# Interleaving the value projection and the next batch's x transposes in a shared PSUM bank, with rescaled semaphore counts

A Trainium2 kernel in raw Bass, reviewed for correctness before it was run.

## The reference

~~~python
import numpy as np
import jax
import jax.numpy as jnp
def _softmax(x, axis=-1):
    return jax.nn.softmax(x, axis=axis)
def _gelu(x):
    return jax.nn.gelu(x, approximate=True)
def _silu(x):
    return jax.nn.silu(x)
def _sigmoid(x):
    return jax.nn.sigmoid(x)
def _layernorm(x, axis=-1, eps=1e-05):
    m = jnp.mean(x, axis=axis, keepdims=True)
    v = jnp.var(x, axis=axis, keepdims=True)
    return (x - m) / jnp.sqrt(v + eps)
def _scatter_add(tgt, idx, src, axis=0):
    return tgt.at[idx].add(src)
def _segment_sum(src, seg, n):
    return jax.ops.segment_sum(src, seg, n)
kernel_name = 'mk_seq_preln_d1_jaxref_r4_85e362'
def setup_inputs(seed: int=0):
    np.random.seed(seed)
    _w = jnp.asarray
    def _L0_attn_setup():
        import jax, jax.numpy as jnp
        import numpy as np
        B, S, D, H = (2, 512, 256, 16)
        HD = D // H
        key = jax.random.key(seed)
        ks = jax.random.split(key, 5)
        return {'x': jax.random.normal(ks[0], (B, S, D), dtype=jnp.float32), 'qkv_w': jax.random.normal(ks[1], (3 * D, D), dtype=jnp.float32) * (1.0 / np.sqrt(D)), 'qkv_b': jax.random.normal(ks[2], (3 * D,), dtype=jnp.float32) * 0.02, 'proj_w': jax.random.normal(ks[3], (D, D), dtype=jnp.float32) * (1.0 / np.sqrt(D)), 'proj_b': jax.random.normal(ks[4], (D,), dtype=jnp.float32) * 0.02}
    _L0_attn_in = _L0_attn_setup()
    def _L0_ffn_setup():
        import jax, jax.numpy as jnp
        import numpy as np
        FP8_MAX = 448.0
        key = jax.random.key(seed)
        k_x, k_w, k_b = jax.random.split(key, 3)
        B, S, IN, OUT = (4, 2048, 256, 256)
        x = jax.random.normal(k_x, (B, S, IN), dtype=jnp.float32)
        w_fp32 = jax.random.normal(k_w, (OUT, IN), dtype=jnp.float32)
        weight_fp8 = w_fp32.astype(jnp.float8_e4m3fn).astype(jnp.float32)
        bias = jax.random.normal(k_b, (OUT,), dtype=jnp.float32)
        input_scale = jnp.ones((1,), dtype=jnp.float32)
        weight_scale = jnp.ones((1,), dtype=jnp.float32)
        return {'x': x, 'weight_fp8': weight_fp8, 'bias': bias, 'input_scale': input_scale, 'weight_scale': weight_scale}
    _L0_ffn_in = _L0_ffn_setup()
    _d = {'L0_attn_x': _L0_attn_in['x'], 'L0_attn_qkv_w': _L0_attn_in['qkv_w'], 'L0_attn_qkv_b': _L0_attn_in['qkv_b'], 'L0_attn_proj_w': _L0_attn_in['proj_w'], 'L0_attn_proj_b': _L0_attn_in['proj_b'], 'L0_ffn_weight_fp8': _L0_ffn_in['weight_fp8'], 'L0_ffn_bias': _L0_ffn_in['bias'], 'L0_ffn_input_scale': _L0_ffn_in['input_scale'], 'L0_ffn_weight_scale': _L0_ffn_in['weight_scale']}
    _x0 = _d['L0_attn_x']
    _d['L0_attn_x'] = jax.random.normal(jax.random.fold_in(jax.random.key(seed), 1), (16, 512, 256), dtype=_x0.dtype)
    del _x0
    return _d
def reference(L0_attn_x, L0_attn_qkv_w, L0_attn_qkv_b, L0_attn_proj_w, L0_attn_proj_b, L0_ffn_weight_fp8, L0_ffn_bias, L0_ffn_input_scale, L0_ffn_weight_scale):
    def _L0_attn_ref(x, qkv_w, qkv_b, proj_w, proj_b):
        import jax, jax.numpy as jnp
        import numpy as np
        B, S, D, H = (2, 512, 256, 16)
        HD = D // H
        b, s, d = x.shape
        qkv = jnp.einsum('bsd,ed->bse', x, qkv_w) + qkv_b
        qkv = qkv.reshape(b, s, 3, H, HD)
        q = jnp.transpose(qkv[:, :, 0], (0, 2, 1, 3))
        k = jnp.transpose(qkv[:, :, 1], (0, 2, 1, 3))
        v = jnp.transpose(qkv[:, :, 2], (0, 2, 1, 3))
        scale = 1.0 / jnp.sqrt(jnp.asarray(HD, dtype=x.dtype))
        scores = jnp.einsum('bhqe,bhke->bhqk', q, k) * scale
        attn = jax.nn.softmax(scores, axis=-1)
        out = jnp.einsum('bhqk,bhke->bhqe', attn, v)
        out = jnp.transpose(out, (0, 2, 1, 3)).reshape(b, s, d)
        out = jnp.einsum('bsd,ed->bse', out, proj_w) + proj_b
        return out
    def _L0_ffn_ref(x, weight_fp8, bias, input_scale, weight_scale):
        import jax, jax.numpy as jnp
        import numpy as np
        FP8_MAX = 448.0
        x_q = jnp.clip(x / input_scale, -FP8_MAX, FP8_MAX)
        x_dq = x_q.astype(jnp.float8_e4m3fn).astype(x.dtype) * input_scale
        w_dq = weight_fp8 * weight_scale
        out = jnp.einsum('bsi,oi->bso', x_dq, w_dq) + bias
        return out
    x = L0_attn_x
    x = x + _L0_attn_ref(_layernorm(x, axis=-1), L0_attn_qkv_w, L0_attn_qkv_b, L0_attn_proj_w, L0_attn_proj_b)
    x = x + _L0_ffn_ref(_layernorm(x, axis=-1), L0_ffn_weight_fp8, L0_ffn_bias, L0_ffn_input_scale, L0_ffn_weight_scale)
    return x
_drawn_inputs = setup_inputs
def setup_inputs(seed=0):
    import zlib
    import numpy as np
    out = dict(_drawn_inputs(seed))
    spreads = {}
    factors = {}
    for name, (base, spread) in spreads.items():
        noise = np.random.default_rng([zlib.crc32(name.encode()), seed]).standard_normal(out[name].shape)
        drawn = base * np.exp(spread * noise) if base else spread * noise
        out[name] = jnp.asarray(drawn.astype(out[name].dtype))
    for name, factor in factors.items():
        out[name] = (out[name] * factor).astype(out[name].dtype)
    return out
~~~

## The kernel before

This version passed the check below.

Parts that the change does not touch are left out, as marked.

~~~python
from contextlib import ExitStack
import concourse.bass as bass
from concourse import mybir
F32 = mybir.dt.float32
BF16 = mybir.dt.bfloat16
F32R = mybir.dt.float32r
U32 = mybir.dt.uint32
ALU = mybir.AluOpType
ACT = mybir.ActivationFunctionType
AX_X = mybir.AxisListType.X
P = 128
B, S, D, H = 16, 512, 256, 16
HD = D // H
SCALE = float(HD) ** -0.5
EPS = 1e-5
NJ = S // P
NC = D // P
HT = P // HD
NT = H // HT
Q_PARTS = [0, 0, 1]
K_PARTS = [0, 1, 0]
PAIRS = [(0, 0), (0, 1), (1, 0)]
FIRST_PAIRS = [(0, 0), (1, 0), (0, 1)]
KR = HD * len(Q_PARTS)
NM = 2
KM = KR + NM
HALF = P // 2
NS = HT // 2
VW = 32
# ... lines 30 to 32 left out
EXPONENT = 0x7F800000
STEPS = 32
UNITS = STEPS // 4
NSLOT = B + 3
LAST_HQ = 10
LAST_LINEAR = (12, 14)
LAST_ROUND = 8
LAST_SLOT = NSLOT - 2
FILL_STEPS = range(3, 12)
LAST_PIECES = ((0, 2), (2, 3), (3, 4))
HALF_STEPS = STEPS // 2
QUARTER = STEPS // 4
NQ = 4
PROJECT_QK = (4, 6, 8, 10)
PROJECT_QK_REST = 12
TRANSPOSE_HQ = 14
LINEAR = (16, 18)
PROJECT_V = (20, 22)
TRANSPOSE_X = (24, 26)
TRANSPOSE_X1 = (0, 2)
PROJECT_OUT = ((28, 30), (0, 2))
TRANSPOSE_MAX = (8, 16, 24, 0)
OUT_BLOCKS = (27, 3, 11, 19)
OUT_BACK = (6, 21)
COPY_OT = (8, 23)
LN1_SUM = (7, 12, 13, 15)
LN1_END = 17
LN2_SUM = (31, 31, 3, 4)
LN2_END = 5
POWER_OF_TWO = 8
ROUNDING_CONSTANT = 9
WARM_FIRST = 3
def block_kernel(nc, x, qkv_wT, qk_bT, v_bT, proj_wT, proj_b, lin_wT, lin_b, in_scale, w_scale, eye, out):
    x_d = x.rearrange("b (p j) d -> b p j d", j=NJ)
    out_d = out.rearrange("b (p j) d -> b p j d", j=NJ)
    with ExitStack() as ctx:
        def sb(name, shape, dt=F32):
            return ctx.enter_context(nc.sbuf_tensor(name, shape, dt))
        def ps(name, shape):
            return ctx.enter_context(nc.psum_tensor(name, shape, F32))
        def sem(name):
            return ctx.enter_context(nc.semaphore(name))
# ... lines 75 to 198 left out
        def copy_first(eng, dst, n, picks, r, half):
            for g in range(2):
                rows = slice(HALF * g + HD * r, HALF * g + HD * (r + 1))
                source = HALF * half + 2 * HD * g
                eng.dma_start(dst[0][rows, 2 * half:2 * half + 2, :].bitcast(F32),
                              parts[source:source + 2 * HD, n, picks[r], :]).then_inc(first_stack[half], 16)
        def bias_column(b, n):
            column = 2 * NT + n if b == 0 and n < 2 else (n % 2) * NT + n // 2
# ... lines 207 to 219 left out
        def _(sp):
            sp.dma_start(xin[0][:], x_d[0]).then_inc(x_in[0], 16)
            sp.dma_start(wqkv, qkv_wT.rearrange("(c p) e -> p c e", p=P)).then_inc(w_in, 16)
            sp.dma_start(ident[:], eye).then_inc(ident_in, 16)
            sp.dma_start(b_qk[:], qk_bT).then_inc(ident_in, 16)
            for dst, src in ((wproj, proj_wT.rearrange("(c p) e -> p c e", p=P)), (b_v[:], v_bT),
# ... lines 226 to 233 left out
            def load(b, par):
                if past(b - 1):
                    sp.wait_ge(xn_ready, b - 1)
                settled()
                sp.dma_start(xin[par][:], x_d[bass.ds(b, 1)].rearrange("a p j d -> (a p) j d")).then_inc(x_in[par], 16)
# ... lines 239 to 268 left out
            def first_slot():
                sp.wait_ge(ones, 1)
                for par in range(2):
                    for g in range(2):
# ... lines 273 to 275 left out
                for half in range(2):
                    sp.wait_ge(whole_ready, 1)
                    for r in (0, 1):
                        copy_first(sp, qs, 0, Q_PARTS, r, half)
# ... lines 280 to 314 left out
            def finish(b):
                for n, (low, high) in enumerate(LAST_PIECES):
                    sp.wait_ge(y_ready, 2 * b + n + 1)
                    sp.dma_start(out_d[b, :, low:high, :], h[:, low:high, :]).then_inc(stored[low // 2], 16)
            load(1, 1)
            run_slots(sp, slot, finish)
            sp.wait_ge(stored[0], 16 * B)
            sp.wait_ge(stored[1], 16 * (B + 1))
        @block.tensor
        def _(pe):
            bank_user = [None, 0, 0]
            def take_bank(name, n, b):
                last, m, before = bank_user
                if last in ("transpose_x", "project_qk", "project_v"):
                    reader, value = {"transpose_x": (xnT_ready, 2 * before), "project_qk": (whole_ready, 4 * before),
                                     "project_v": (v_ready, 2 * before)}[last]
                    pe.wait_ge(reader, value + m + 1)
                elif last == "project_out":
                    pe.wait_ge(h_ready, 2 * before + m + 1)
                elif last == "transpose_hq":
                    pe.wait_ge(hqT_ready, before + 1)
                elif last == "linear":
                    pe.wait_ge(y_ready, 2 * before + m + 1)
                bank_user[:] = [name, n, b]
            def transpose_x(u, c):
                first = u == 0
                bank = ps_t[:, c, :] if first else ps_m[:]
                if not first:
                    take_bank("transpose_x", c, u)
                pe.wait_ge(xn_ready, u + 1)
                for j in range(NJ):
                    last = nc.tensor.transpose(bank[:, j * P:(j + 1) * P], xn[:, j, c * P:(c + 1) * P], ident[:])
                last.then_inc(xt_done, 1)
            def project_qk(u, n, rest=False):
                bank = ps_m[:]
                if not rest:
                    take_bank("project_qk", n, u)
                if n == 0:
                    pe.wait_ge(xnT_low, 2 * u + 2)
                first = (n % 2) * D + (n // 2) * P
                products = [(pw, px, c) for pw, px in PAIRS for c in range(NC)]
                if n == 3:
                    products = products[3:] if rest else products[:3]
                for m, (pw, px, c) in enumerate(products):
                    last = nc.tensor.matmul(bank, wqkv_p[:, pw, c, first:first + P], xnT_p[:, px, c, :],
                                            start=(m == 0 and not rest), stop=(m == 2 and rest) or m == 5)
                if n < 3 or rest:
                    last.then_inc(qk_done, 1)
            def project_first(n):
                first = (n % 2) * D + (n // 2) * P
                bank = ps_s[:, n // 2, n % 2, :]
                if n == 2:
                    pe.wait_ge(wv_ready, 2)
                for m, (pw, px) in enumerate(FIRST_PAIRS):
                    for c in range(NC):
                        if n == 0:
                            if m == 0:
                                pe.wait_ge(wqkv_ready, 4)
                                pe.wait_ge(xnT_ready, c + 1)
                            if m == 1:
                                pe.wait_ge(w_low, 4)
                            if m == 2:
                                pe.wait_ge(xnT_low, c + 1)
                        columns = w_first[:, pw, n, c, :] if n < 2 else wqkv_p[:, pw, c, first:first + P]
                        last = nc.tensor.matmul(bank, columns, xnT_p[:, px, c, :],
                                                start=(m == 0 and c == 0), stop=(m == 2 and c == NC - 1))
                last.then_inc(qk_done, 1)
            def first_slot():
                pe.wait_ge(ones, 2)
                for i in range(WARM_FIRST):
                    nc.tensor.matmul(ps_m[:], vt[0][:, 0, 0:P // VW, :], vt[0][:, 1], start=True, stop=True)
                pe.wait_ge(ident_in, 32)
                for c in range(NC):
                    transpose_x(0, c)
                for n in range(2 * NT):
                    project_first(n)
                bias()
                for half in range(2):
                    project_v(0, half)
            def project_v(b, half):
                bank = ps_t[:, half, :] if b == 0 else ps_m[:]
                if b > 0:
                    take_bank("project_v", half, b)
                for j in range(2):
                    tok = slice((2 * half + j) * P, (2 * half + j + 1) * P)
                    for m, (pw, px) in enumerate(PAIRS):
                        for c in range(NC):
                            last = nc.tensor.matmul(bank[:, j * D:(j + 1) * D], xnT_p[:, px, c, tok],
                                                    wqkv_p[:, pw, c, 2 * D:3 * D],
                                                    start=(m == 0 and c == 0), stop=(m == 2 and c == NC - 1))
                last.then_inc(v_done, 1)
            def transpose_max(b, r):
                pe.wait_ge(max_done, STEPS * b + (r + 1) * QUARTER)
                nc.tensor.transpose(ps_s[0:2 * QUARTER, 1, 0, 0:P], mx[:, r].rearrange("p g c -> p (g c)"),
                                    ident[:]).then_inc(mt_done, 1)
            def project_out(b, half, j, bank=None):
                if bank is None:
                    if j == 0:
                        take_bank("project_out", half, b)
                    bank = ps_m[:]
                if j == 0 and b == 0:
                    pe.wait_ge(const_p, 6)
                if half == 0 and j == 0:
                    pe.wait_ge(oT_low, NT * b + NT)
                tok = slice((2 * half + j) * P, (2 * half + j + 1) * P)
                for m, (pw, px) in enumerate(PAIRS):
                    for t in range(NT):
                        last = nc.tensor.matmul(bank[:, j * D:(j + 1) * D], oT_p[:, px, t, tok],
                                                wproj_p[:, pw, t, :],
                                                start=(m == 0 and t == 0), stop=(m == 2 and t == NT - 1))
                if j == 1:
                    last.then_inc(proj_done, 1)
            def transpose_hq(b):
                take_bank("transpose_hq", 0, b)
                if b == 0:
                    pe.wait_ge(const_p, 6)
# ... lines 431 to 436 left out
                last.then_inc(xq_done, 1)
            def linear(b, half, bank=None):
                if b == 0:
                    pe.wait_ge(const_p, 6)
                if bank is None:
                    take_bank("linear", half, b)
                    bank = ps_m[:]
                    if half == 0:
                        pe.wait_ge(hqT_ready, b + 1)
                for j in range(2):
                    tok = slice((2 * half + j) * P, (2 * half + j + 1) * P)
                    for c in range(NC):
                        for part in range(2):
                            last = nc.tensor.matmul(bank[:, j * D:(j + 1) * D], hqT[:, c, tok], wlin_p[:, part, c, :],
                                                    start=(c == 0 and part == 0),
                                                    stop=(c == NC - 1 and part == 1))
                last.then_inc(lin_done, 1)
            def scores_t(b, par, s, g):
                n, w = s // 4, s % 4
                t, odd, kp = n // 4, n // 2 % 2, n % 2
                slot = NS * t + 2 * odd + w % 2
                if s % QUARTER == 0 and g == 0:
                    pe.wait_ge(rows_in[s // QUARTER], 64 * b + 64)
                    if b == 0:
                        pe.wait_ge(ks_ones, 4 * 16)
                    if b == 0 and s == 0:
                        pe.wait_ge(v_ready, 2)
                if past(2 * STEPS * b + 2 * s + g - 1):
                    pe.wait_ge(exp_done, 2 * STEPS * b + 2 * s + g - 1)
                keys = slice((2 * kp + w // 2) * P, (2 * kp + w // 2 + 1) * P)
                rows = slice(HALF * g, HALF * g + KM)
                nc.tensor.matmul(ps_t[:, g, :], ks[par][rows, slot, keys], qs[par][rows, slot, :],
                                 start=True, stop=True).then_inc(st_done, 1)
            def scores(b, par, s, g, first, last):
                t, slot = s // (STEPS // 2), s // NJ
                if first:
                    if b == 0 and s in (0, STEPS // 4):
                        pe.wait_ge(first_stack[s // (STEPS // 4)], 192)
                    elif s in (0, STEPS // 2):
                        pe.wait_ge(stacked[t][par], stack_count(b, t))
                    if b == 0 and s == 1:
# ... lines 478 to 480 left out
                    if s % QUARTER == 1 and past(STEPS * b + s - QUARTER):
                        pe.wait_ge(nmax_split, 8 * b + 2 * (s // QUARTER))
                queries = slice(s % NJ * P, (s % NJ + 1) * P)
                rows = slice(HALF * g, HALF * g + KR)
                done = nc.tensor.matmul(ps_s[:, s % 2, g, :], qs[par][rows, slot, queries],
                                        ks[par][rows, slot, :], start=True, stop=True)
                if last:
                    done.then_inc(s_done, 1)
            def values(b, par, n, a):
                t, odd, kp = n // 4, n // 2 % 2, n % 2
                if a == 0:
                    if n == 0:
                        pe.wait_ge(v_ready, 2 * b + 2)
                    early = 2 if b == B - 1 and n == UNITS - 1 else 0
                    pe.wait_ge(exp_done, 2 * (STEPS * b + 4 * n + 4 - early))
                    if kp == 0:
                        if past(4 * b + n // 2):
                            pe.wait_ge(ot_ready, 4 * b + n // 2)
                if a == 1 and b == B - 1 and n == UNITS - 1:
                    pe.wait_ge(exp_done, 2 * (STEPS * b + 4 * n + 4))
                for i in range(4):
                    head = HT * t + NS * (i // 2) + 2 * odd + i % 2
                    last = nc.tensor.matmul(ps_o[32 * i:32 * i + VW, :], vt[par][:, 2 * kp + a, head, :],
                                            pt[n % 2][:, i, a, :], start=(kp == 0 and a == 0),
                                            stop=(kp == 1 and a == 1))
                if a == 1:
                    last.then_inc(pv_done, 1)
            def slot(u, par, present):
# ... lines 509 to 511 left out
                for s in range(STEPS):
                    bt, st = (u - 2, s + HALF_STEPS) if s < HALF_STEPS else (u - 1, s - HALF_STEPS)
                    if 0 <= bt < B:
                        scores_t(bt, bt % 2, st, 0)
# ... lines 516 to 523 left out
                    if s in TRANSPOSE_MAX[:3] and present(1):
                        transpose_max(u - 1, TRANSPOSE_MAX.index(s))
                    if s in PROJECT_OUT[1] and present(3):
                        project_out(u - 3, 1, PROJECT_OUT[1].index(s))
                    if u == 1 and s in TRANSPOSE_X1:
                        transpose_x(1, TRANSPOSE_X1.index(s))
                    if s in PROJECT_QK and present(0):
                        project_qk(u, PROJECT_QK.index(s))
                    if s == PROJECT_QK_REST and present(0):
                        project_qk(u, 3, rest=True)
                    steps_hq, steps_linear = (LAST_HQ, LAST_LINEAR) if u == LAST_SLOT else (TRANSPOSE_HQ, LINEAR)
                    if s == steps_hq and present(3):
                        transpose_hq(u - 3)
                    if s in steps_linear and present(3):
                        linear(u - 3, steps_linear.index(s))
                    if s in PROJECT_V and present(0):
                        project_v(u, PROJECT_V.index(s))
                    if s in TRANSPOSE_X and u > 0 and present(-1):
                        transpose_x(u + 1, TRANSPOSE_X.index(s))
                    if s in PROJECT_OUT[0] and present(2, B - 1):
                        project_out(u - 2, 0, PROJECT_OUT[0].index(s))
                    if u == LAST_SLOT and s in FILL_STEPS:
                        for i in range(2 - s % 2):
                            nc.tensor.matmul(ps_s[:, 0, i, :], wqkv_p[:, 0, 0, 0:P], wqkv_p[:, 0, 0, 0:S],
                                             start=True, stop=True)
                    if s % 2:
                        n, a = st // 4 - 1, s // 2 % 2
                        if n >= 0 and 0 <= bt < B:
# ... lines 552 to 554 left out
            def bias():
                pe.wait_ge(consts, 16 * 7)
                pe.wait_ge(const_v, 2)
                for t in range(NT):
                    last = nc.tensor.matmul(ps_o[:, 0:D], b_v_rep[:, t, :], wproj[:, t, :],
                                            start=(t == 0), stop=(t == NT - 1))
                last.then_inc(bias_done, 1)
            def project_last(t, picks, final):
                for half in range(2):
                    for j in range(2):
                        tok = slice((2 * half + j) * P, (2 * half + j + 1) * P)
                        for pw, px in picks:
                            last = nc.tensor.matmul(ps_s[:, half, j, 0:D], oT_p[:, px, t, tok], wproj_p[:, pw, t, :],
# ... lines 568 to 571 left out
            def finish(b):
# ... lines 573 to 583 left out
                for n, (low, high) in enumerate(LAST_PIECES):
# ... lines 585 to 592 left out
                    for j in range(low, high):
                        tok = slice(j * P, (j + 1) * P)
                        for c in range(NC):
                            for part in range(2):
                                last = nc.tensor.matmul(ps_s[:, j // 2, j % 2, D:2 * D], hqT[:, c, tok],
                                                        wlin_p[:, part, c, :], start=(c == 0 and part == 0),
                                                        stop=(c == NC - 1 and part == 1))
                    last.then_inc(lin_done, 1)
            run_slots(pe, slot, finish)
        @block.scalar
        def _(act):
            def exps(b, s, a):
                n, w = s // 4, s % 4
                if w == 0 and a == 0 and past(UNITS * b + n - 1):
                    act.wait_ge(pv_done, UNITS * b + n - 1)
                if b == 0 and s == 0 and a == 0:
                    act.wait_ge(const_v, 3)
                    act.wait_ge(const_p, 6)
                act.wait_ge(st_done, 2 * (STEPS * b + s) + a + 1)
                nc.scalar.activation(pt[n % 2][:, w % 2 + 2 * a, w // 2, :], ps_t[:, a, :], ACT.Exp, scale=SCALE).then_inc(exp_done, 1)
            def copy_v(b, par, half):
                act.wait_ge(v_done, 2 * b + half + 1)
                if isinstance(b, int) and b == 0:
                    act.wait_ge(ones, 3)
                if past(UNITS * (b - 1)):
                    act.wait_ge(pv_done, UNITS * (b - 1))
                bank = ps_t[:, half, :] if b == 0 else ps_m[:]
                nc.scalar.copy(vt[par][:, 2 * half:2 * half + 2, :, 0:HD],
                               bank.rearrange("p (j h e) -> p j h e", j=2, h=H)).then_inc(v_ready, 1)
            def copy_xnT(b, c):
                bank = ps_t[:, c, :] if b == 0 else ps_m[:]
                act.wait_ge(xt_done, 2 * b + c + 1)
                if b == 0:
                    nc.scalar.copy(xnT_p[:, 0, c, :], bank).then_inc(xnT_ready, 1)
                    return
                nc.scalar.copy(xn[:, :, c * P:(c + 1) * P], bank.rearrange("p (j m) -> p j m", j=NJ)).then_inc(xnT_ready, 1)
            def copy_oT(b, t):
                act.wait_ge(oT_ready, NT * b + t + 1)
                if past(b):
                    act.wait_ge(proj_done, 2 * b)
                nc.scalar.copy(oT_p[:, 0, t, :], oT[:]).then_inc(oT_high, 1)
            def copy_qk(b, par, n):
                t, bias = n // 2, bias_column(b, n)
                bank = ps_s[:, n // 2, n % 2, :] if isinstance(b, int) and b == 0 else ps_m[:]
                act.wait_ge(qk_done, 4 * b + n + 1)
                if b == 1 and t == 0:
                    for half in range(2):
                        act.wait_ge(first_stack[half], 192)
                elif b > 0:
                    act.wait_ge(stacked[t][1 - par], stack_count(b - 1, t))
                if b == 0:
                    nc.scalar.activation(parts[:, n, 0, :].bitcast(F32R), bank, ACT.Identity,
                                         bias=bias).then_inc(whole_ready, 1)
                    return
                nc.scalar.activation(parts[:, n, 1, :], bank, ACT.Identity, bias=bias).then_inc(whole_ready, 1)
            def copy_hqT(b):
                act.wait_ge(xq_done, b + 1)
                if past(b):
                    act.wait_ge(lin_done, 2 * b)
                nc.scalar.copy(hqT[:].rearrange("p c n -> p (c n)"), ps_m[:].bitcast(BF16)).then_inc(hqT_ready, 1)
            def stack_k(half):
                act.wait_ge(whole_ready, 2)
                for r in (0, 2):
                    copy_first(act, ks, 1, K_PARTS, r, half)
                act.wait_ge(low_ready, 2)
                copy_first(act, ks, 1, K_PARTS, 1, half)
            def first_slot():
                for c in range(NC):
                    copy_xnT(0, c)
                act.wait_ge(ident_in, 32)
                copy_qk(0, 0, 0)
                copy_qk(0, 0, 1)
                stack_k(0)
                copy_qk(0, 0, 2)
                copy_qk(0, 0, 3)
                copy_v(0, 0, 0)
                copy_v(0, 0, 1)
            def slot(u, par, present):
                if u == 0:
                    first_slot()
                    return
                for s in range(STEPS):
                    bt, st = (u - 2, s + HALF_STEPS) if s < HALF_STEPS else (u - 1, s - HALF_STEPS)
                    if 0 <= bt < B:
                        exps(bt, st, 0)
                        exps(bt, st, 1)
# ... lines 679 to 681 left out
                        copy_oT(u - 2, 1)
                    if u < 2 and s in TRANSPOSE_X1:
                        copy_xnT(u, TRANSPOSE_X1.index(s))
                    if s in PROJECT_QK[:3] and present(0):
                        copy_qk(u, par, PROJECT_QK.index(s))
                    if s == PROJECT_QK_REST and present(0):
                        copy_qk(u, par, 3)
                    if s == (LAST_HQ if u == LAST_SLOT else TRANSPOSE_HQ) and present(3):
                        copy_hqT(u - 3)
                    if s in PROJECT_V and present(0):
                        copy_v(u, par, PROJECT_V.index(s))
                    if s in TRANSPOSE_X and u > 0 and present(-1):
                        copy_xnT(u + 1, TRANSPOSE_X.index(s))
            def finish(b):
                copy_oT(b, 1)
                for n, (low, high) in enumerate(LAST_PIECES):
                    act.wait_ge(xq_done, b + n + 1)
                    if n == 0:
                        act.wait_ge(lin_done, 2 * b)
                    psb = (ps_t[:, 0, :], ps_t[:, 1, :], ps_m[:])[n].bitcast(BF16)
                    nc.scalar.copy(hqT[:, :, low * P:high * P],
                                   psb[:, 0:S].rearrange("p (c n) -> p c n", c=NC)[:, :, 0:(high - low) * P]
                                   ).then_inc(hqT_ready, 1)
            act.wait_ge(half_set, 1)
            nc.scalar.activation(table[:], half_neg[:, 0:1], ACT.Exp)
            act.wait_ge(w_in, 16)
            for n in range(2):
                for c in range(NC):
                    nc.scalar.copy(w_first[:, 0, n, c, :].rearrange("p (h x s) -> p h x s", h=2, s=2),
                                   wqkv[:, c, n * D:n * D + P].rearrange("p (x h s) -> p h x s", h=2, s=2)
                                   ).then_inc(wqkv_ready, 1)
            nc.scalar.copy(wqkv_p[:, 0], wqkv).then_inc(wv_ready, 1)
            run_slots(act, slot, finish)
        @block.vector
        def _(dve):
            def prepare():
                dve.wait_ge(rs1_ready, 1)
                for j in range(NJ):
                    last = dve.tensor_scalar(xn[:, j, :], xin[0][:, j, :], nm1[:, j:j + 1], rs1[:, j:j + 1],
                                             ALU.add, ALU.mult)
                last.then_inc(xn_ready, 1)
                for n in range(2):
                    for c in range(NC):
                        dve.wait_ge(wqkv_ready, 2 * n + c + 1)
                        dve.tensor_tensor(w_first[:, 1, n, c, :].rearrange("p (h x s) -> p h x s", h=2, s=2),
                                          wqkv[:, c, n * D:n * D + P].rearrange("p (x h s) -> p h x s", h=2, s=2),
                                          w_first[:, 0, n, c, :].bitcast(F32).rearrange("p (h x s) -> p h x s", h=2, s=2),
                                          ALU.subtract).then_inc(w_low, 1)
                for c in range(NC):
                    dve.wait_ge(xnT_ready, c + 1)
                    dve.tensor_tensor(xnT_p[:, 1, c, :], ps_t[:, c, :], xnT_p[:, 0, c, :].bitcast(F32),
                                      ALU.subtract).then_inc(xnT_low, 1)
                dve.wait_ge(wv_ready, 1)
                dve.tensor_tensor(wqkv_p[:, 1], wqkv, wqkv_p[:, 0].bitcast(F32), ALU.subtract).then_inc(wv_ready, 1)
                dve.wait_ge(ident_in, 32)
                for n in range(2 * NT):
                    if n == 2:
                        dve.wait_ge(consts, 16 * 7)
                        dve.reciprocal(s_inv[:], s_in[:]).then_inc(const_v, 1)
# ... lines 741 to 743 left out
                        ln1_finish(1)
                    dve.wait_ge(whole_ready, n + 1)
                    dve.scalar_tensor_tensor(out=parts[:, n, 1, :], in0=ps_s[:, n // 2, n % 2, :],
                                             scalar=bias_column(0, n), in1=parts[:, n, 0, :],
# ... lines 748 to 757 left out
            def ln1_sum(b, par, j):
                if j == 0:
                    dve.wait_ge(x_in[par], 8 * (b - par) + 16)
                    if past(b):
                        dve.wait_ge(xn_ready, b)
                dve.bn_stats(st1[:, j, :], xin[par][:, j, :]).then_inc(ln1_sums, 1)
            def ln1_finish(b):
# ... lines 765 to 806 left out
            def out_reciprocal(b, g):
                dve.wait_ge(ot_ready, 4 * b + g + 1)
                dve.reciprocal(rden[:], ot[:, :, HD]).then_inc(rden_ready, 1)
            def out_back(b, t):
                dve.wait_ge(on_ready, 4 * b + 2 * t + 2)
                if past(NT * b + t):
                    dve.wait_ge(oT_low, NT * b + t)
                dve.transpose(oT[:], on[:].rearrange("p a c -> p (a c)")).then_inc(oT_ready, 1)
            def add_residual(b, half, bank=ps_m[:]):
                dve.wait_ge(proj_done, 2 * b + half + 1)
                if half == 0:
# ... lines 818 to 909 left out
            def finish(b):
# ... lines 911 to 914 left out
                dve.tensor_tensor(on[:, :, HD:2 * HD], ot[:, :, 0:HD],
                                  rden[:].unsqueeze(2).to_broadcast([P, S // 32, HD]), ALU.mult).then_inc(on_ready, 1)
                out_back(b, 1)
                dve.wait_ge(oT_high, NT * b + 2)
# ... lines 919 to 936 left out
                for n, (low, high) in enumerate(LAST_PIECES):
# ... lines 938 to 954 left out
                    dve.tensor_tensor(hq[:, tok], hn[:, tok], cr[:, tok], ALU.subtract).then_inc(hq_ready, 1)
                for n, (low, high) in enumerate(LAST_PIECES):
                    tok = slice(low, high)
                    dve.wait_ge(lin_done, 2 * b + n + 1)
                    dve.wait_ge(hb_ready, b + low // 2 + 1)
                    half, js = low // 2, slice(low % 2, (high - 1) % 2 + 1)
                    dve.scalar_tensor_tensor(out=h[:, tok, :], in0=ps_s[:, half, js, D:2 * D], scalar=s_in[:, 0:1],
                                             in1=hb[:, tok, :], op0=ALU.mult, op1=ALU.add).then_inc(y_ready, 1)
# ... lines 963 to 968 left out
        @block.gpsimd
        def _(pool):
            def settled():
                pool.sem_inc(met, 1)
            def layernorm_x(b, par):
                pool.wait_ge(ln1_ready, 2 * b + 2)
                pool.tensor_tensor(rs1[:], ve1[:], half_neg[:], ALU.pow).then_inc(rs1_ready, 1)
                pool.wait_ge(rs1_ready, b + 1)
                if past(b):
                    pool.wait_ge(xt_done, 2 * b)
                settled()
                if past(b):
                    pool.wait_ge(xnT_low, 2 * b)
                settled()
                if b == 0:
                    return
                for j in range(NJ):
                    last = pool.tensor_scalar(xn[:, j, :], xin[par][:, j, :], nm1[:, j:j + 1], rs1[:, j:j + 1],
                                              ALU.add, ALU.mult)
                last.then_inc(xn_ready, 1)
            def low_xnT(b, c):
                pool.wait_ge(xnT_ready, 2 * b + c + 1)
                if past(b):
                    pool.wait_ge(v_done, 2 * b)
                whole = xn[:, :, c * P:(c + 1) * P]
                high, low = (xnT_p[:, i, c, :].rearrange("p (j m) -> p j m", j=NJ) for i in range(2))
                pool.tensor_copy(high, whole).then_inc(xnT_high, 1)
                pool.wait_ge(xnT_high, 2 * (b - 1) + c + 1)
                pool.tensor_tensor(low, whole, high.bitcast(F32), ALU.subtract).then_inc(xnT_low, 1)
            def low_oT(b, t):
                pool.wait_ge(oT_high, NT * b + t + 1)
                if past(b):
                    pool.wait_ge(proj_done, 2 * b)
# ... lines 1002 to 1009 left out
            def split(b, n):
                pool.wait_ge(whole_ready, 4 * b + n + 1)
                pool.tensor_copy(parts[:, n, 0, :].bitcast(F32R), parts[:, n, 1, :]).then_inc(high_ready, 1)
                pool.wait_ge(high_ready, 4 * (b - 1) + n + 1)
# ... lines 1014 to 1059 left out
            def slot(u, par, present):
# ... lines 1061 to 1075 left out
                if present(3):
                    round_fp8(u - 3)
                    add_linear_bias(u - 3)
                if present(0) and u > 0:
                    split(u, 2)
                if present(2):
                    out_divide(u - 2, 2)
                if present(0) and u > 0:
                    split(u, 3)
                if present(2):
                    low_oT(u - 2, 0)
                if present(-1):
                    layernorm_x(u + 1, 1 - par)
                if present(2, B - 1):
                    out_divide(u - 2, 3)
                if present(2):
                    add_bias(u - 2)
                if present(2, B - 1):
                    low_oT(u - 2, 1)
                if present(-1) and u > 0:
                    low_xnT(u + 1, 0)
                    low_xnT(u + 1, 1)
# ... lines 1098 to 1107 left out
            def split_lin():
                pool.wait_ge(ident_in, 32)
                pool.tensor_copy(ident_b[:], ident[:]).then_inc(const_p, 1)
                pool.tensor_scalar(wlin_rest, wlin, s_w[:, 0:1], 0.0, ALU.mult, ALU.add).then_inc(const_p, 1)
                pool.wait_ge(const_p, 4)
# ... lines 1113 to 1115 left out
            def finish(b):
                for half in range(2):
# ... lines 1118 to 1124 left out
                    pool.tensor_scalar(rs2[:, tok], rs2[:, tok], s_inv[:, 0:1], 0.0, ALU.mult,
                                       ALU.add).then_inc(rs2_ready, 1)
            pool.memset(nmax[:], 1.0).then_inc(ones, 1)
            pool.memset(vt[0][:], 1.0).then_inc(ones, 1)
            pool.memset(vt[1][:], 1.0).then_inc(ones, 1)
            pool.wait_ge(half_set, 1)
            layernorm_x(0, 0)
            split_proj()
            run_slots(pool, slot, finish, prepare)
def kernel(L0_attn_x, L0_attn_qkv_w, L0_attn_qkv_b, L0_attn_proj_w, L0_attn_proj_b,
# ... lines 1135 to 1153 left out
    args = [nc.dram_tensor(k, v.shape, mybir.dt.from_np(v.dtype), kind="ExternalInput").ap()
            for k, v in arrays.items()]
    out = nc.dram_tensor("out_0", (B, S, D), F32, kind="ExternalOutput").ap()
# ... lines 1157 to 1160 left out
~~~

## The change

The two half-size value projections and the two full transposes of the next batch's normalised x become four equal pieces at steps 20, 22, 24 and 26. Each piece projects one 128-token block of V into `ps_m[:, 0:D]`, transposes half of one x column block into `ps_m[:, D:2 * D]`, and is drained by two shorter ScalarE copies. `xt_done`, `xnT_ready`, `v_done` and `v_ready` now count four per batch. GpSimd runs `layernorm_x` earlier because x is now needed at step 20.

~~~diff
--- before.py
+++ after.py
@@ -46,10 +46,9 @@
 PROJECT_QK = (4, 6, 8, 10)
 PROJECT_QK_REST = 12
 TRANSPOSE_HQ = 14
 LINEAR = (16, 18)
-PROJECT_V = (20, 22)
-TRANSPOSE_X = (24, 26)
+VALUES_AND_X = (20, 22, 24, 26)
 TRANSPOSE_X1 = (0, 2)
 PROJECT_OUT = ((28, 30), (0, 2))
 TRANSPOSE_MAX = (8, 16, 24, 0)
 OUT_BLOCKS = (27, 3, 11, 19)
@@ -324,12 +323,16 @@
         def _(pe):
             bank_user = [None, 0, 0]
             def take_bank(name, n, b):
                 last, m, before = bank_user
-                if last in ("transpose_x", "project_qk", "project_v"):
-                    reader, value = {"transpose_x": (xnT_ready, 2 * before), "project_qk": (whole_ready, 4 * before),
-                                     "project_v": (v_ready, 2 * before)}[last]
-                    pe.wait_ge(reader, value + m + 1)
+                if last in ("transpose_x", "project_qk"):
+                    reader, value = {"transpose_x": (xnT_ready, 4 * before + 2 * m + 2),
+                                     "project_qk": (whole_ready, 4 * before + m + 1)}[last]
+                    pe.wait_ge(reader, value)
+                elif last == "values_and_x":
+                    pe.wait_ge(v_ready, NJ * before + m + 1)
+                    if before < B - 1:
+                        pe.wait_ge(xnT_ready, 4 * (before + 1) + m + 1)
                 elif last == "project_out":
                     pe.wait_ge(h_ready, 2 * before + m + 1)
                 elif last == "transpose_hq":
                     pe.wait_ge(hqT_ready, before + 1)
@@ -343,9 +346,9 @@
                     take_bank("transpose_x", c, u)
                 pe.wait_ge(xn_ready, u + 1)
                 for j in range(NJ):
                     last = nc.tensor.transpose(bank[:, j * P:(j + 1) * P], xn[:, j, c * P:(c + 1) * P], ident[:])
-                last.then_inc(xt_done, 1)
+                last.then_inc(xt_done, 2)
             def project_qk(u, n, rest=False):
                 bank = ps_m[:]
                 if not rest:
                     take_bank("project_qk", n, u)
@@ -369,9 +372,9 @@
                     for c in range(NC):
                         if n == 0:
                             if m == 0:
                                 pe.wait_ge(wqkv_ready, 4)
-                                pe.wait_ge(xnT_ready, c + 1)
+                                pe.wait_ge(xnT_ready, 2 * c + 2)
                             if m == 1:
                                 pe.wait_ge(w_low, 4)
                             if m == 2:
                                 pe.wait_ge(xnT_low, c + 1)
@@ -388,22 +391,27 @@
                     transpose_x(0, c)
                 for n in range(2 * NT):
                     project_first(n)
                 bias()
-                for half in range(2):
-                    project_v(0, half)
-            def project_v(b, half):
-                bank = ps_t[:, half, :] if b == 0 else ps_m[:]
-                if b > 0:
-                    take_bank("project_v", half, b)
-                for j in range(2):
-                    tok = slice((2 * half + j) * P, (2 * half + j + 1) * P)
-                    for m, (pw, px) in enumerate(PAIRS):
-                        for c in range(NC):
-                            last = nc.tensor.matmul(bank[:, j * D:(j + 1) * D], xnT_p[:, px, c, tok],
-                                                    wqkv_p[:, pw, c, 2 * D:3 * D],
-                                                    start=(m == 0 and c == 0), stop=(m == 2 and c == NC - 1))
+                for i in range(NJ):
+                    project_values(ps_t[:, i // 2, i % 2 * D:(i % 2 + 1) * D], 0, i)
+            def project_values(bank, b, i):
+                tok = slice(i * P, (i + 1) * P)
+                for m, (pw, px) in enumerate(PAIRS):
+                    for c in range(NC):
+                        last = nc.tensor.matmul(bank, xnT_p[:, px, c, tok], wqkv_p[:, pw, c, 2 * D:3 * D],
+                                                start=(m == 0 and c == 0), stop=(m == 2 and c == NC - 1))
                 last.then_inc(v_done, 1)
+            def values_and_x(u, i):
+                take_bank("values_and_x", i, u)
+                project_values(ps_m[:, 0:D], u, i)
+                if u < B - 1:
+                    c, half = i // 2, i % 2
+                    pe.wait_ge(xn_ready, u + 2)
+                    for j in range(2):
+                        last = nc.tensor.transpose(ps_m[:, D + j * P:D + (j + 1) * P],
+                                                   xn[:, 2 * half + j, c * P:(c + 1) * P], ident[:])
+                    last.then_inc(xt_done, 1)
             def transpose_max(b, r):
                 pe.wait_ge(max_done, STEPS * b + (r + 1) * QUARTER)
                 nc.tensor.transpose(ps_s[0:2 * QUARTER, 1, 0, 0:P], mx[:, r].rearrange("p g c -> p (g c)"),
                                     ident[:]).then_inc(mt_done, 1)
@@ -459,9 +467,9 @@
                     pe.wait_ge(rows_in[s // QUARTER], 64 * b + 64)
                     if b == 0:
                         pe.wait_ge(ks_ones, 4 * 16)
                     if b == 0 and s == 0:
-                        pe.wait_ge(v_ready, 2)
+                        pe.wait_ge(v_ready, 4)
                 if past(2 * STEPS * b + 2 * s + g - 1):
                     pe.wait_ge(exp_done, 2 * STEPS * b + 2 * s + g - 1)
                 keys = slice((2 * kp + w // 2) * P, (2 * kp + w // 2 + 1) * P)
                 rows = slice(HALF * g, HALF * g + KM)
@@ -489,9 +497,9 @@
             def values(b, par, n, a):
                 t, odd, kp = n // 4, n // 2 % 2, n % 2
                 if a == 0:
                     if n == 0:
-                        pe.wait_ge(v_ready, 2 * b + 2)
+                        pe.wait_ge(v_ready, NJ * b + NJ)
                     early = 2 if b == B - 1 and n == UNITS - 1 else 0
                     pe.wait_ge(exp_done, 2 * (STEPS * b + 4 * n + 4 - early))
                     if kp == 0:
                         if past(4 * b + n // 2):
@@ -535,12 +543,10 @@
                     if s == steps_hq and present(3):
                         transpose_hq(u - 3)
                     if s in steps_linear and present(3):
                         linear(u - 3, steps_linear.index(s))
-                    if s in PROJECT_V and present(0):
-                        project_v(u, PROJECT_V.index(s))
-                    if s in TRANSPOSE_X and u > 0 and present(-1):
-                        transpose_x(u + 1, TRANSPOSE_X.index(s))
+                    if s in VALUES_AND_X and present(0):
+                        values_and_x(u, VALUES_AND_X.index(s))
                     if s in PROJECT_OUT[0] and present(2, B - 1):
                         project_out(u - 2, 0, PROJECT_OUT[0].index(s))
                     if u == LAST_SLOT and s in FILL_STEPS:
                         for i in range(2 - s % 2):
@@ -609,24 +615,33 @@
                     act.wait_ge(const_v, 3)
                     act.wait_ge(const_p, 6)
                 act.wait_ge(st_done, 2 * (STEPS * b + s) + a + 1)
                 nc.scalar.activation(pt[n % 2][:, w % 2 + 2 * a, w // 2, :], ps_t[:, a, :], ACT.Exp, scale=SCALE).then_inc(exp_done, 1)
-            def copy_v(b, par, half):
-                act.wait_ge(v_done, 2 * b + half + 1)
-                if isinstance(b, int) and b == 0:
+            def copy_v(b, par, i):
+                act.wait_ge(v_done, NJ * b + i + 1)
+                if b == 0:
                     act.wait_ge(ones, 3)
                 if past(UNITS * (b - 1)):
                     act.wait_ge(pv_done, UNITS * (b - 1))
-                bank = ps_t[:, half, :] if b == 0 else ps_m[:]
-                nc.scalar.copy(vt[par][:, 2 * half:2 * half + 2, :, 0:HD],
-                               bank.rearrange("p (j h e) -> p j h e", j=2, h=H)).then_inc(v_ready, 1)
+                nc.scalar.copy(vt[par][:, i, :, 0:HD],
+                               ps_m[:, 0:D].rearrange("p (h e) -> p h e", h=H)).then_inc(v_ready, 1)
+            def copy_first_v(half):
+                act.wait_ge(v_done, 2 * half + 2)
+                act.wait_ge(ones, 3)
+                nc.scalar.copy(vt[0][:, 2 * half:2 * half + 2, :, 0:HD],
+                               ps_t[:, half, :].rearrange("p (j h e) -> p j h e", j=2, h=H)).then_inc(v_ready, 2)
+            def copy_x_half(b, i):
+                c, half = i // 2, i % 2
+                act.wait_ge(xt_done, 4 * b + i + 1)
+                nc.scalar.copy(xn[:, 2 * half:2 * half + 2, c * P:(c + 1) * P],
+                               ps_m[:, D:2 * D].rearrange("p (j m) -> p j m", j=2)).then_inc(xnT_ready, 1)
             def copy_xnT(b, c):
                 bank = ps_t[:, c, :] if b == 0 else ps_m[:]
-                act.wait_ge(xt_done, 2 * b + c + 1)
+                act.wait_ge(xt_done, 4 * b + 2 * c + 2)
                 if b == 0:
-                    nc.scalar.copy(xnT_p[:, 0, c, :], bank).then_inc(xnT_ready, 1)
+                    nc.scalar.copy(xnT_p[:, 0, c, :], bank).then_inc(xnT_ready, 2)
                     return
-                nc.scalar.copy(xn[:, :, c * P:(c + 1) * P], bank.rearrange("p (j m) -> p j m", j=NJ)).then_inc(xnT_ready, 1)
+                nc.scalar.copy(xn[:, :, c * P:(c + 1) * P], bank.rearrange("p (j m) -> p j m", j=NJ)).then_inc(xnT_ready, 2)
             def copy_oT(b, t):
                 act.wait_ge(oT_ready, NT * b + t + 1)
                 if past(b):
                     act.wait_ge(proj_done, 2 * b)
@@ -664,10 +679,10 @@
                 copy_qk(0, 0, 1)
                 stack_k(0)
                 copy_qk(0, 0, 2)
                 copy_qk(0, 0, 3)
-                copy_v(0, 0, 0)
-                copy_v(0, 0, 1)
+                copy_first_v(0)
+                copy_first_v(1)
             def slot(u, par, present):
                 if u == 0:
                     first_slot()
                     return
@@ -687,12 +702,12 @@
                     if s == PROJECT_QK_REST and present(0):
                         copy_qk(u, par, 3)
                     if s == (LAST_HQ if u == LAST_SLOT else TRANSPOSE_HQ) and present(3):
                         copy_hqT(u - 3)
-                    if s in PROJECT_V and present(0):
-                        copy_v(u, par, PROJECT_V.index(s))
-                    if s in TRANSPOSE_X and u > 0 and present(-1):
-                        copy_xnT(u + 1, TRANSPOSE_X.index(s))
+                    if s in VALUES_AND_X and present(0):
+                        copy_v(u, par, VALUES_AND_X.index(s))
+                        if u < B - 1:
+                            copy_x_half(u + 1, VALUES_AND_X.index(s))
             def finish(b):
                 copy_oT(b, 1)
                 for n, (low, high) in enumerate(LAST_PIECES):
                     act.wait_ge(xq_done, b + n + 1)
@@ -727,9 +742,9 @@
                                           wqkv[:, c, n * D:n * D + P].rearrange("p (x h s) -> p h x s", h=2, s=2),
                                           w_first[:, 0, n, c, :].bitcast(F32).rearrange("p (h x s) -> p h x s", h=2, s=2),
                                           ALU.subtract).then_inc(w_low, 1)
                 for c in range(NC):
-                    dve.wait_ge(xnT_ready, c + 1)
+                    dve.wait_ge(xnT_ready, 2 * c + 2)
                     dve.tensor_tensor(xnT_p[:, 1, c, :], ps_t[:, c, :], xnT_p[:, 0, c, :].bitcast(F32),
                                       ALU.subtract).then_inc(xnT_low, 1)
                 dve.wait_ge(wv_ready, 1)
                 dve.tensor_tensor(wqkv_p[:, 1], wqkv, wqkv_p[:, 0].bitcast(F32), ALU.subtract).then_inc(wv_ready, 1)
@@ -974,9 +989,9 @@
                 pool.wait_ge(ln1_ready, 2 * b + 2)
                 pool.tensor_tensor(rs1[:], ve1[:], half_neg[:], ALU.pow).then_inc(rs1_ready, 1)
                 pool.wait_ge(rs1_ready, b + 1)
                 if past(b):
-                    pool.wait_ge(xt_done, 2 * b)
+                    pool.wait_ge(xt_done, 4 * b)
                 settled()
                 if past(b):
                     pool.wait_ge(xnT_low, 2 * b)
                 settled()
@@ -986,11 +1001,11 @@
                     last = pool.tensor_scalar(xn[:, j, :], xin[par][:, j, :], nm1[:, j:j + 1], rs1[:, j:j + 1],
                                               ALU.add, ALU.mult)
                 last.then_inc(xn_ready, 1)
             def low_xnT(b, c):
-                pool.wait_ge(xnT_ready, 2 * b + c + 1)
+                pool.wait_ge(xnT_ready, 4 * b + 2 * c + 2)
                 if past(b):
-                    pool.wait_ge(v_done, 2 * b)
+                    pool.wait_ge(v_done, NJ * b)
                 whole = xn[:, :, c * P:(c + 1) * P]
                 high, low = (xnT_p[:, i, c, :].rearrange("p (j m) -> p j m", j=NJ) for i in range(2))
                 pool.tensor_copy(high, whole).then_inc(xnT_high, 1)
                 pool.wait_ge(xnT_high, 2 * (b - 1) + c + 1)
@@ -1081,12 +1096,12 @@
                 if present(2):
                     out_divide(u - 2, 2)
                 if present(0) and u > 0:
                     split(u, 3)
+                if present(-1):
+                    layernorm_x(u + 1, 1 - par)
                 if present(2):
                     low_oT(u - 2, 0)
-                if present(-1):
-                    layernorm_x(u + 1, 1 - par)
                 if present(2, B - 1):
                     out_divide(u - 2, 3)
                 if present(2):
                     add_bias(u - 2)
~~~

## The check

The check is the build for the chip, then a run in the instruction-level simulator with its race detector on. The run must end, and the outputs must be finite and agree with the reference within bounds. The ways it can end:

A. it passes
B. a data race: two accesses to the same memory (SBUF, PSUM or DRAM) that nothing orders, a PSUM bank conflict among them
C. a semaphore race: a wait that different increments can meet, or an increment or clear that is not ordered with a wait and can change what the wait sees
D. deadlock or hang: instructions wait on each other for ever, whether the build finds the cycle, the simulator stops, or the run times out
E. NaN or inf turns up in an output or on the way
F. wrong values: finite, but they differ from the reference by more than the check allows
G. a read of memory that was never written or still holds another tile's data, or an access out of bounds
H. the build refuses the kernel: no space, an operand or instruction that the hardware rules do not allow, or a check of the builder such as low-precision accumulation
I. the chip stops the program with an error

## The review, before the run

**Sharing `ps_m` within a piece (least trust).** `ps_m` holds 512 fp32 per partition, exactly one 2 KiB bank. `values_and_x` calls `project_values(ps_m[:, 0:D], u, i)`, whose last matmul does `last.then_inc(v_done, 1)`. PE then goes on to the transposes into `ps_m[:, D + j * P:D + (j + 1) * P]`, and its only wait in between is `pe.wait_ge(xn_ready, u + 2)`, a GpSimd event.

On ScalarE, `copy_v` at b = 1 waits only for `act.wait_ge(v_done, NJ * b + i + 1)` and then reads `ps_m[:, 0:D]`. For u=1, i=0, once `v_done` reaches 5, the ScalarE read and the two PE transpose writes are both free to run. Nothing orders them in either direction. `xt_done` is waited for only afterwards, in `copy_x_half`, and `take_bank` protects only the next piece.

The columns are disjoint, but bank and partitions are the same. The Trainium skill's "PSUM — Partial Sum Buffer" page says a TensorE write beside a ScalarE read of one bank and quadrant collides even at disjoint columns, so ordering must be per bank. The pattern recurs in all four pieces of u=1..14, 56 times. ScalarE is often still in `exps` when the transposes run, but that is timing, not order.

The old code never did this. `project_v` signalled after filling the bank, `project_out` signals only at `j == 1`, and `linear` signals after both blocks. `finish` gives its three transposes three separate banks. The new `copy_first_v` also waits for `2 * half + 2`, a complete bank of `ps_t`.

**Reuse of `ps_m` between pieces.** Safe: `take_bank` waits for `v_ready >= NJ * before + m + 1` and, if `before < B - 1`, `xnT_ready >= 4 * (before + 1) + m + 1`. For u=15 there is no transpose and no second wait.

**Counts.**
- `xt_done`: batches 0 and 1 give 2+2 from `transpose_x`; later batches give four ones. `4 * b` in `layernorm_x` and `4 * b + i + 1` in `copy_x_half` match.
- `xnT_ready`: `copy_xnT` gives 2 per column block, `copy_x_half` 1 per half. `4 * b + 2 * c + 2` means a whole column block in both cases.
- `v_done`: 4 per batch; `low_xnT` waits for `NJ * b`, so all V reads of the old `xnT_p` are done.
- `v_ready`: 2+2 for batch 0, then four ones. The waits `4` in `scores_t` and `NJ * b + NJ` in `values` match.

Each of these semaphores is raised only by compute instructions of a single engine, so no wait is ambiguous. The increments of 2 on compute instructions are unusual and carry a small risk of build refusal.

**`xn` overwritten in place.** Piece i transposes `xn[:, 2*half:2*half+2, c cols]`, and `copy_x_half` overwrites exactly that region after its `xt_done`. Later pieces read disjoint regions. `low_xnT` waits for both halves.

**Accumulation bits.** The V group in `ps_m[:, 0:D]` finishes before the transposes. A later `start=True` in the bank clears bits, not data, so values survive.

**Deadlock.** PE step 20 waits for `layernorm_x(u+1)`, which needs `ln1_ready` from DVE's step 17 and earlier GpSimd work such as `split(u, 3)` from step 12. `low_oT(u - 2, 0)` now follows it. DVE first needs that at `out_back(b, 1)`, step 21, after step 17. No cycle shows.

**`vt` and layout.** `vt[par][:, i, :, 0:HD]` from 256 columns as (h e) matches. The `pv_done` guard for slot reuse is unchanged. The token order and the product order are as before, so numerics are unchanged.

Chances: A 15%, B 73%, C 2%, D 3%, E 1%, F 2%, G 1%, H 2%, I 1%.

Forecast: B.

## The result

The version failed with a data race.

~~~text
PsumBankConflict: PSUM bank conflict (core 0): Activation READ(ps_m) and the earlier PE WRITE(ps_m) both use PSUM bank 7, partitions 0-31, and nothing orders them: the earlier instruction is PE instruction #155 and engine Activation is only synchronized with PE instructions through #153. Two engines may not access one 2048-byte PSUM bank within the same 32-partition quadrant at the same time, reads included and whether or not their bytes overlap (here partitions 0-127 on PE and 0-127 on Activation): the bank is one single-ported RAM per partition and the hardware does not arbitrate. On trn2 the NEFF runs to completion and NRT reports TRAINIUM_NC_ERROR_TYPE_PSUM_COLLISION (NRT_EXEC_COMPLETED_WITH_ERR, code 1004), a colliding read can return corrupted data and a colliding Activation or DVE write is mostly dropped; measured for every pairing of a PE write, an Activation read or write and a DVE read or write in one block, clean across quadrants and across banks. Order the two with a semaphore wait, or put them on different banks. (neuron-cc's scheduler fences such pairs, in a pass concourse does not run; Tile serializes the accesses to each PSUM bank.)
Prior Instruction I-1497 :  PE Matmult out=[dt.float32@ps_m_set+384:[[512, 128], [1, 128]]] in=[dt.float32@ident_set:[[128, 128], [1, 128]], dt.float32@xn_set+256:[[1024, 128], [1, 128]]] start_tensor_calc=True stop_tensor_calc=True is_transpose=True tile_size=(128, 128) tile_position=(0, 0)  update:S[xt_done]++1
Current Instruction I-8547 : ACT TensorCopy wait:S[v_done]>=5 out=[dt.float32@vt1_set:[[2048, 128], [32, 16], [1, 16]]] in=[dt.float32@ps_m_set:[[512, 128], [1, 256]]]  update:S[v_ready]++1
~~~

## The repair

A later version passed the same check. Against the failing version:

~~~diff
--- before.py
+++ after.py
@@ -612,20 +612,20 @@
                 if w == 0 and a == 0 and past(UNITS * b + n - 1):
                     act.wait_ge(pv_done, UNITS * b + n - 1)
                 if b == 0 and s == 0 and a == 0:
                     act.wait_ge(const_v, 3)
                     act.wait_ge(const_p, 6)
                 act.wait_ge(st_done, 2 * (STEPS * b + s) + a + 1)
                 nc.scalar.activation(pt[n % 2][:, w % 2 + 2 * a, w // 2, :], ps_t[:, a, :], ACT.Exp, scale=SCALE).then_inc(exp_done, 1)
             def copy_v(b, par, i):
                 act.wait_ge(v_done, NJ * b + i + 1)
-                if b == 0:
-                    act.wait_ge(ones, 3)
+                if b < B - 1:
+                    act.wait_ge(xt_done, 4 * (b + 1) + i + 1)
                 if past(UNITS * (b - 1)):
                     act.wait_ge(pv_done, UNITS * (b - 1))
                 nc.scalar.copy(vt[par][:, i, :, 0:HD],
                                ps_m[:, 0:D].rearrange("p (h e) -> p h e", h=H)).then_inc(v_ready, 1)
             def copy_first_v(half):
                 act.wait_ge(v_done, 2 * half + 2)
                 act.wait_ge(ones, 3)
                 nc.scalar.copy(vt[0][:, 2 * half:2 * half + 2, :, 0:HD],
                                ps_t[:, half, :].rearrange("p (j h e) -> p j h e", j=2, h=H)).then_inc(v_ready, 2)
~~~

## Why

**The fault.** `ps_m` is one PSUM bank. `values_and_x` fills it in two parts, and each part signals separately:

- `project_values(ps_m[:, 0:D], u, i)` ends in `last.then_inc(v_done, 1)`.
- Two transposes then write `ps_m[:, D + j * P:D + (j + 1) * P]`, and the second one raises `xt_done`.

On ScalarE, `copy_v` waited for `act.wait_ge(v_done, NJ * b + i + 1)` and then read `ps_m[:, 0:D]`. That wait orders the read after the V matmuls and says nothing of the transposes behind them. PE's only wait between the two parts is `pe.wait_ge(xn_ready, u + 2)`, which ScalarE does not raise. So the read and the two transpose writes had no order in either direction.

**The message, counted out.** The current instruction waits for `S[v_done]>=5` and writes `vt1_set`. That is `copy_v` with b = 1, i = 0, since 4·1 + 0 + 1 = 5.

The prior instruction writes `ps_m_set+384`, which is D + 1·P, so j = 1. It reads `xn_set+256`, which is block 1 of `xn` at column 0, so half = 0, c = 0 and i = 0. It also carries the `xt_done` increment, as the last transpose of a piece does. It must be the piece of u = 1: the next piece cannot begin before `take_bank` sees `v_ready` at 5, and this very copy raises it to 5.

ScalarE was known to be synchronized with PE through #153, while the write was #155. That fits the V matmul at #153 and the two transposes at #154 and #155, if waits are not numbered. The pages do not show the numbering.

The bytes do not overlap: the read covers columns 0 to 255 and the transposes write 256 to 511. The conflict is over the bank, as the message says.

**How far it reaches.** By the code the same gap stands in all four pieces for u = 1 to 14, 56 pieces in all. At u = 15 there are no transposes. The run reports only the first.

**The repair.** The added lines cure it:

`if b < B - 1:`
`    act.wait_ge(xt_done, 4 * (b + 1) + i + 1)`

For b = 1, i = 0 the value is 9. Batches 0 and 1 leave `xt_done` at 4 + 4 = 8, so 9 is the last transpose of this piece. ScalarE now reads only after PE has finished its writes to the bank for that piece.

The other side was already covered. The next PE user of `ps_m` goes through `take_bank`, which waits for `v_ready` of the piece and, where the piece has transposes, for its `xnT_ready`. The guard `b < B - 1` matches PE's `if u < B - 1`, so the last batch does not wait for transposes that are never issued.

This is a real order, not a silenced check. Its price is that the V copy can no longer run beside the transposes. The wait of the same value in `copy_x_half` becomes redundant.

The removed `if b == 0:` / `act.wait_ge(ones, 3)` has nothing to do with the fault. In the lines shown, `slot` returns at u = 0 and batch 0 uses `copy_first_v`, which has its own `ones` wait.

**Not settled.** The detector reports missing order. The text does not say whether the two accesses overlapped in simulated time. A separate bank for the transposes would also separate the two accesses (not run), and nothing shows that a bank was free.

## On a chip

It could do harm on a chip whenever the ScalarE read and the PE transposes overlap in time. The Trainium skill's "PSUM — Partial Sum Buffer" page reports that a TensorE write beside a ScalarE read of one bank and quadrant raises a collision error, even at disjoint columns, with the run ending in status 1004 and the read mostly returning wrong data. How often the two would overlap in this kernel is not shown.

## The review in hindsight

The review was right in letter, place and trip. What decided it was to list PE's waits between `v_done` and the transposes, find only `xn_ready`, and then judge the two accesses by bank instead of by column. It named u=1, i=0 and `v_done` at 5, which is the wait value in the message. The comparison with `project_out`, which signals only at `j == 1`, showed the convention that the change broke: one signal after the whole bank is filled.

The 2% it gave to the build refusing the kernel, partly over increments of 2, did not matter, since the run got past the build. Its remark that ScalarE "is often still in `exps`" rests on no shown timing, but the argument did not use it. No real flaw.

## What to carry to other kernels

When a change packs two products into one PSUM bank and signals each one separately, check that the reader of the first waits for the last write to the bank, not only for its own columns, or that the later write waits for that reader. Disjoint columns do not help: bank and 32-partition quadrant decide. Check both directions, the read against the later writes of the same piece and the next piece's writes against every reader. Where the writer skips its second part on the last trip, the reader's wait needs the same condition.
